# A change to a kernel

A Trainium2 kernel in Tile for eight cores. Each change is traced through the code before it is run; then its result is given, and at the end why.

## The inputs

From the reference program:

~~~python
kernel_name = 'mk_adaln_d1_jaxref_r8_90efab'
~~~

The reference program's inputs, by name, type and shape, before any split over the cores:

~~~text
L0_attn_x: bfloat16 [4, 1024, 128]
L0_attn_conv_w: bfloat16 [128, 1, 4]
L0_attn_conv_b: bfloat16 [128]
L0_attn_x_proj_dt_w: bfloat16 [64, 128]
L0_attn_dt_proj_w: bfloat16 [128, 64]
L0_attn_dt_proj_b: bfloat16 [128]
L0_attn_B_proj_w: bfloat16 [16, 128]
L0_attn_C_proj_w: bfloat16 [16, 128]
L0_attn_A_log: bfloat16 [128, 16]
L0_attn_D_param: bfloat16 [128]
L0_ffn_gate_w: bfloat16 [8, 128]
L0_ffn_gate_b: bfloat16 [8]
L0_ffn_w1: bfloat16 [8, 128, 176]
L0_ffn_b1: bfloat16 [8, 176]
L0_ffn_w3: bfloat16 [8, 128, 176]
L0_ffn_b3: bfloat16 [8, 176]
L0_ffn_w2: bfloat16 [8, 176, 128]
L0_ffn_b2: bfloat16 [8, 128]
L0_ffn_sw1: bfloat16 [128, 176]
L0_ffn_sb1: bfloat16 [176]
L0_ffn_sw3: bfloat16 [128, 176]
L0_ffn_sb3: bfloat16 [176]
L0_ffn_sw2: bfloat16 [176, 128]
L0_ffn_sb2: bfloat16 [128]
L0_c: bfloat16 [4, 128]
L0_wmod: bfloat16 [128, 768]
~~~

## The kernel

This version passes the check below.

~~~python
import ml_dtypes
import numpy as np
import concourse.bass as bass
import concourse.tile as tile
from concourse import mybir
from concourse.libnrt import (
    PhysicalAddress,
    get_dma_mask_from_physical,
    logical_to_physical_core_id,
)
F32 = mybir.dt.float32
F32R = mybir.dt.float32r
I32 = mybir.dt.int32
BF16 = mybir.dt.bfloat16
ACT = mybir.ActivationFunctionType
ALU = mybir.AluOpType
AX = mybir.AxisListType
POOL = mybir.EngineType.Pool
P = 128
NT = 4
T = 512
G = 16
E = 8
HP = 192
BP = {1, 3, 5, 7, 9, 11, 13}
HP_ = {0, 2, 4, 6, 8, 10, 12}
def input_shard_spec():
    return {
        "L0_attn_x": (("core_a", "core_b"), None, None),
        "L0_c": (("core_a", "core_b"), None),
    }
def _constants():
    ident = np.eye(P)
    sel = np.broadcast_to(np.array([0.0, 1.0]), (P, 2))
    return np.concatenate([ident, sel], axis=1).astype(ml_dtypes.bfloat16)
def _route(arm, rank):
    src = int(arm) % 128
    lg = arm.logical - arm.logical % 8 + rank
    dst = logical_to_physical_core_id(lg, arm.node_id_4, trn_type="TRN2")
    pa = PhysicalAddress.from_phys(dst, node_id=arm.node_id_4)
    return pa, get_dma_mask_from_physical(src, dst)
def kernel(tc, ins, outs):
    nc = tc.nc
    I = {k.replace("L0_attn_", "a_").replace("L0_ffn_", "f_").replace("L0_", ""): v[tuple(slice(None) for _ in v.shape)] for k, v in ins.items()}
    out = outs[0]
    const_d = nc.inline_tensor(_constants(), name="const_tab")
    with (
        tc.sbuf_pool(name="const", bufs=1) as cp,
        tc.sbuf_pool(name="work", bufs=1) as wp,
        tc.sbuf_pool(name="scan", bufs=4) as sp,
        tc.psum_pool(name="psum", bufs=7) as pp,
        tc.psum_pool(name="psum_y", bufs=1) as py,
    ):
        carry = [cp.tile([P, 1], BF16, name=f"carry{q}") for q in range(G)]
        gather = cp.tile([P, 8, T], BF16, name="gather")
        for cq in carry:
            nc.vector.memset(cq[:], 0.0)
        nc.gpsimd.memset(gather[:], 0.0)
        with tc.collective(
            replica_groups=[list(range(8))], shared_outs=[*(cq[:] for cq in carry), gather[:]], sems=G + 2
        ) as cc:
            _body(tc, nc, I, out, const_d, cp, wp, sp, pp, py, carry, gather, cc)
def _body(tc, nc, I, out, const_d, cp, wp, sp, pp, py, carry, gather, cc):
    def ps(shape, dt=F32):
        return pp.tile(shape, dt, name="ps", tag="ps")
    x = I["a_x"]
    pid_sp = nc.sync.partition_id()
    pid_v = nc.vector.partition_id()
    tok0 = nc.sync.snap((pid_sp % 2) * T)
    for arm in tc.SwitchCoreId([POOL]):
        me = arm.logical % 8
        cc.wait_entry_barrier(synchronizes=[gather[:], *(cq[:] for cq in carry)])
        if me % 2:
            n = bin(_route(arm, me - 1)[1]).count("1")
            for q in range(G):
                cc.wait_inc(cc.sems[q], n, acquire=[carry[q][:]])
    const = cp.tile([P, 128 + 2], BF16, name="const")
    x_sb = cp.tile([P, NT, P], BF16, name="x_sb")
    xh = cp.tile([P, P], BF16, name="xh")
    colb = cp.tile([P, 4], BF16, name="colb")
    rows = cp.tile([40, P], BF16, name="rows")
    wmod = cp.tile([P, 6 * P], BF16, name="wmod")
    convw = cp.tile([P, 4], BF16, name="convw")
    wx = cp.tile([64, P], BF16, name="wx")
    wdt = cp.tile([P, 64], BF16, name="wdt")
    alog = cp.tile([P, 16], BF16, name="alog")
    nc.vector.memset(xh[:], 1.0)
    nc.sync.dma_start(out=x_sb[:], in_=x[0, bass.ds(tok0, T), :].rearrange("(p j) d -> p j d", j=NT))
    nc.scalar.dma_start(out=const[:], in_=const_d[:, :])
    nc.sync.dma_start(out=xh[0:3, :], in_=x[0, 509:512, :])
    nc.scalar.dma_start(out=colb[:, 0:1], in_=I["c"][0, :].unsqueeze(1))
    nc.sync.dma_start(out=wmod[:], in_=I["wmod"][:, :])
    nc.scalar.dma_start(out=rows[0:16, :], in_=I["a_B_proj_w"][:, :])
    nc.sync.dma_start(out=convw[:], in_=I["a_conv_w"][:, 0, :])
    nc.scalar.dma_start(out=rows[16:32, :], in_=I["a_C_proj_w"][:, :])
    nc.gpsimd.dma_start(out=colb[:, 1:2], in_=I["a_conv_b"].unsqueeze(1))
    nc.gpsimd.dma_start(out=colb[:, 2:3], in_=I["a_dt_proj_b"].unsqueeze(1))
    nc.gpsimd.dma_start(out=colb[:, 3:4], in_=I["a_D_param"].unsqueeze(1))
    nc.sync.dma_start(out=wx[:], in_=I["a_x_proj_dt_w"][:, :])
    nc.sync.dma_start(out=wdt[:], in_=I["a_dt_proj_w"][:, :])
    nc.sync.dma_start(out=alog[:], in_=I["a_A_log"][:, :])
    nc.sync.dma_start(out=rows[32:40, :], in_=I["f_gate_w"][:, :])
    gateb = cp.tile([P, E], BF16, name="gateb")
    w1m = cp.tile([P, E + 1, P], BF16, name="w1m")
    w3m = cp.tile([P, E + 1, P], BF16, name="w3m")
    w1r = cp.tile([P, E + 1, 64], BF16, name="w1r")
    w3r = cp.tile([P, E + 1, 64], BF16, name="w3r")
    w2m = cp.tile([P, E + 1, P], BF16, name="w2m")
    w2r = cp.tile([P, 5, P], BF16, name="w2r")
    b13 = cp.tile([E + 1, 2, HP], BF16, name="b13")
    b2 = cp.tile([E + 1, P], BF16, name="b2")
    nc.gpsimd.memset(w1r[:], 0.0)
    nc.gpsimd.memset(w3r[:], 0.0)
    nc.gpsimd.memset(w2r[:], 0.0)
    nc.gpsimd.memset(b13[:], 0.0)
    ident = const[:, 0:128]
    sel = const[:, 128:130]
    identf = cp.tile([P, P], F32, name="identf")
    nc.vector.tensor_copy(identf[:], ident)
    identr = cp.tile([P, P], F32R, name="identr")
    nc.vector.tensor_copy(identr[:], ident)
    mask = cp.tile([P, 1], F32, name="mask")
    half_v = nc.vector.snap(pid_v % 2)
    nc.vector.tensor_copy(mask[:], sel[:, bass.ds(half_v, 1)])
    def rstd_of(mv, n, name):
        v = wp.tile([P, n], F32, name=name + "v")
        nc.vector.tensor_scalar(v[:], mv[:, :, 1], 1e-5, None, ALU.add)
        r = wp.tile([P, n], F32, name=name)
        sh = wp.tile([P, n], I32, name=name + "i")
        nc.vector.tensor_scalar(sh[:], v[:].bitcast(I32), 1, None, ALU.logical_shift_right)
        nc.vector.tensor_scalar(r[:].bitcast(I32), sh[:], -1, 0x5F3759DF, ALU.mult, ALU.add)
        t = wp.tile([P, n], F32, name=name + "t")
        for _ in range(3):
            nc.vector.scalar_tensor_tensor(t[:], r[:], -0.5, r[:], ALU.mult, ALU.mult)
            nc.vector.tensor_tensor(t[:], t[:], v[:], ALU.mult)
            nc.vector.scalar_tensor_tensor(r[:], t[:], 1.5, r[:], ALU.add, ALU.mult)
        return r
    st = wp.tile([P, 5, 6], F32, name="st")
    mv = wp.tile([P, 5, 2], F32, name="mv")
    for j in range(5):
        src = x_sb[:, j, :] if j < 4 else xh[:]
        nc.vector.bn_stats(st[:, j, :], src)
        nc.vector.bn_aggr(mv[:, j, :], st[:, j, :])
    r1 = rstd_of(mv, 5, "r1")
    z = wp.tile([P, 5, P], F32R, name="z")
    for j in range(5):
        src = x_sb[:, j, :] if j < 4 else xh[:]
        nc.vector.tensor_scalar(z[:, j, :], src, mv[:, j, 0:1], r1[:, j : j + 1], ALU.subtract, ALU.mult)
    sc = wp.tile([P, 4], F32, name="sc")
    s3 = wp.tile([P, 3], BF16, name="s3")
    nc.scalar.activation(sc[:, 0:1], colb[:, 0:1], ACT.Silu)
    nc.vector.tensor_copy(s3[:, 0:1], sc[:, 0:1])
    nc.vector.tensor_tensor(sc[:, 1:2], sc[:, 0:1], s3[:, 0:1], ALU.subtract)
    nc.vector.tensor_copy(s3[:, 1:2], sc[:, 1:2])
    nc.vector.tensor_tensor(s3[:, 2:3], sc[:, 1:2], s3[:, 1:2], ALU.subtract)
    mod_ps = ps([P, 5, 3])
    for i in range(5):
        nc.tensor.matmul(mod_ps[:, i, :], wmod[:, i * P : (i + 1) * P], s3[:], start=True, stop=True)
    mod = cp.tile([P, 5], F32, name="mod")
    nc.vector.tensor_reduce(mod[:], mod_ps[:], AX.X, ALU.add)
    sca1 = cp.tile([P, 2], F32, name="sca1")
    nc.vector.tensor_scalar(sca1[:, 0:1], mod[:, 1:2], 1.0, None, ALU.add)
    nc.vector.tensor_scalar(sca1[:, 1:2], mod[:, 4:5], 1.0, None, ALU.add)
    zT = ps([P, NT, P])
    for j in range(NT):
        nc.tensor.matmul(zT[:, j, :], z[:, j, :], identr[:], start=True, stop=True)
    zhT = ps([P, 4])
    nc.tensor.matmul(zhT[:], z[0:4, 4, :], identr[0:4, 0:4], start=True, stop=True)
    hT = cp.tile([P, T + 4], F32R, name="hT")
    nc.scalar.activation(
        hT[:, 4 : T + 4].rearrange("p (c j) -> p j c", j=NT), zT[:], ACT.Identity, bias=mod[:, 0:1], scale=sca1[:, 0:1]
    )
    hh = wp.tile([P, 3], F32, name="hh")
    nc.vector.tensor_scalar(hh[:], zhT[:, 0:3], sca1[:, 0:1], mod[:, 0:1], ALU.mult, ALU.add)
    nc.vector.tensor_scalar(hT[:, 1:4], hh[:], mask[:], None, ALU.mult)
    cols = cp.tile([P, 4], F32, name="cols")
    nc.vector.tensor_copy(cols[:], colb[:])
    conv_b, dt_b, d_col = (cols[:, i : i + 1] for i in (1, 2, 3))
    convf = wp.tile([P, 4], F32, name="convf")
    nc.vector.tensor_copy(convf[:], convw[:])
    diagc = cp.tile([P, 4, P], F32R, name="diagc")
    for k in range(4):
        nc.vector.tensor_scalar(diagc[:, k, :], identf[:], convf[:, k : k + 1], None, ALU.mult)
    wdt_ps = ps([64, P], BF16)
    nc.tensor.transpose(wdt_ps[:], wdt[:], ident)
    wdtT = wp.tile([64, P], BF16, name="wdtT")
    nc.vector.tensor_copy(wdtT[:], wdt_ps[:])
    m_ps = ps([P, P])
    nc.tensor.matmul(m_ps[:], wx[:], wdtT[:], start=True, stop=True)
    mg = cp.tile([P, P], F32R, name="mg")
    nc.vector.tensor_copy(mg[:], m_ps[:])
    rows_ps = ps([P, 40], BF16)
    nc.tensor.transpose(rows_ps[:], rows[:], ident[0:40, 0:40])
    bcT = cp.tile([P, 32], F32R, name="bcT")
    nc.vector.tensor_copy(bcT[:], rows_ps[:, 0:32])
    gateT = cp.tile([P, E], BF16, name="gateT")
    nc.vector.tensor_copy(gateT[:], rows_ps[:, 32:40])
    def clamp(dst, src, shape, name):
        sg = wp.tile(shape, F32, name=name + "_s")
        nc.vector.tensor_scalar(sg[:], src, 0.0, 2.0, ALU.is_ge, ALU.mult)
        nc.vector.tensor_scalar(sg[:], sg[:], -1.0, None, ALU.add)
        ab = wp.tile(shape, F32, name=name + "_a")
        nc.vector.tensor_tensor(ab[:], src, sg[:], ALU.mult)
        nc.vector.scalar_tensor_tensor(dst, ab[:], 0.25, sg[:], ALU.max, ALU.mult)
    ga = cp.tile([P, 1], F32, name="ga")
    clamp(ga[:], mod[:, 2:3], [P, 1], "ga")
    cv = ps([P, T])
    for k in range(4):
        nc.tensor.matmul(cv[:], diagc[:, k, :], hT[:, 1 + k : 1 + k + T], start=(k == 0), stop=(k == 3))
    xc = cp.tile([P, T], F32R, name="xc")
    nc.scalar.activation(xc[:], cv[:], ACT.Silu, bias=conv_b)
    dt = cp.tile([P, T], F32, name="dt")
    u = cp.tile([P, T], BF16, name="u")
    rp = ps([P, T])
    nc.tensor.matmul(rp[:], mg[:], xc[:], start=True, stop=True)
    bc_ps = ps([P, NT, 32])
    for j in range(NT):
        nc.tensor.matmul(bc_ps[:, j, :], xc[:, j * P : (j + 1) * P], bcT[:], start=True, stop=True)
    bc = cp.tile([P, NT, 32], BF16, name="bc")
    nc.vector.tensor_copy(bc[:], bc_ps[:])
    nc.scalar.activation(dt[:], rp[:], ACT.Softplus, bias=dt_b)
    nA = cp.tile([P, G], F32, name="nA")
    nc.scalar.activation(nA[:], alog[:], ACT.Exp)
    nc.vector.tensor_scalar(nA[:], nA[:], -1.0, None, ALU.mult)
    nc.vector.scalar_tensor_tensor(u[:], xc[:], ga[:], dt[:], ALU.mult, ALU.mult)
    acc = py.tile([P, NT, P], F32, name="acc")
    prod = {}
    def bcast(n):
        t = ps([P, 2, T], BF16)
        for i in range(2):
            for j in range(NT):
                nc.tensor.transpose(
                    t[:, i, j * P : (j + 1) * P], bc[:, j, 16 * i + n : 16 * i + n + 1].to_broadcast([P, P]), ident
                )
        a = sp.tile([P, T], BF16, name="a")
        nc.scalar.activation(a[:], dt[:], ACT.Exp, scale=nA[:, n : n + 1])
        b = sp.tile([P, T], BF16, name="b")
        if n in BP:
            tb = sp.tile([P, T], BF16, name="tb")
            nc.scalar.copy(tb[:], t[:, 0, :])
            nc.gpsimd.tensor_tensor(b[:], u[:], tb[:], ALU.mult)
        else:
            nc.vector.tensor_tensor(b[:], u[:], t[:, 0, :], ALU.mult)
        if n in HP_:
            tcc = sp.tile([P, T], BF16, name="tcc")
            nc.scalar.copy(tcc[:], t[:, 1, :])
            cb = tcc[:]
        else:
            cb = t[:, 1, :]
        prod[n] = (a, b, cb)
    hs = {}
    def scan(n):
        a, b, _ = prod[n]
        h = sp.tile([P, T], BF16, name="h")
        nc.vector.tensor_tensor_scan(h[:], a[:], b[:], carry[n][:], ALU.mult, ALU.add)
        hs[n] = h
        for arm in tc.SwitchCoreId([POOL]):
            me = arm.logical % 8
            if me % 2 == 0:
                pa, m = _route(arm, me + 1)
                cc.remote_dma(
                    carry[n][:],
                    h[:, T - 1 : T],
                    remote_sem=cc.sems[n],
                    pid=pa.pnc,
                    routing_id=pa.rid,
                    dma_engine_mask=m,
                )
    def combine(n):
        hc = sp.tile([P, T], BF16, name="hc")
        eng = nc.gpsimd if n in HP_ else nc.vector
        eng.tensor_tensor(hc[:], hs[n][:], prod[n][2], ALU.mult)
        for j in range(NT):
            nc.tensor.matmul(acc[:, j, :], hc[:, j::NT], ident, start=False, stop=False, skip_group_check=True)
    bcast(0)
    bcast(1)
    diagd = cp.tile([P, P], F32R, name="diagd")
    dga = cp.tile([P, 1], F32, name="dga")
    nc.gpsimd.tensor_tensor(dga[:], ga[:], d_col, ALU.mult)
    nc.gpsimd.tensor_scalar(diagd[:], identf[:], dga[:], None, ALU.mult)
    nc.tensor.matmul(
        acc[:], ident, x_sb[:].rearrange("p j d -> p (j d)"), start=True, stop=False, skip_group_check=True
    )
    for j in range(NT):
        nc.tensor.matmul(acc[:, j, :], xc[:, j::NT], diagd[:], start=False, stop=False, skip_group_check=True)
    for n in range(G):
        if n + 2 < G:
            bcast(n + 2)
        scan(n)
        if n:
            combine(n - 1)
    combine(G - 1)
    nc.sync.dma_start(out=gateb[:], in_=I["f_gate_b"].unsqueeze(0).to_broadcast([P, E]))
    for i, n in ((0, "1"), (1, "3")):
        wm, wr = (w1m, w1r) if i == 0 else (w3m, w3r)
        wv, sv = I["f_w" + n].rearrange("e d h -> d e h"), I["f_sw" + n]
        nc.sync.dma_start(out=wm[:, E, :], in_=sv[:, 0:P])
        nc.sync.dma_start(out=wr[:, E, 0:48], in_=sv[:, P:176])
        nc.sync.dma_start(out=wm[:, 0:E, :], in_=wv[:, :, 0:P])
        nc.sync.dma_start(out=wr[:, 0:E, 0:48], in_=wv[:, :, P:176])
        nc.sync.dma_start(out=b13[0:E, i, 0:176], in_=I["f_b" + n][:, :])
        nc.sync.dma_start(out=b13[E : E + 1, i, 0:176], in_=I["f_sb" + n].unsqueeze(0))
    nc.sync.dma_start(out=w2m[:, 0:E, :], in_=I["f_w2"][:, 0:P, :].rearrange("e h d -> h e d"))
    nc.sync.dma_start(out=w2m[:, E, :], in_=I["f_sw2"][0:P, :])
    w2v = I["f_w2"].rearrange("(q i) h d -> q i h d", i=2)
    for i in range(2):
        nc.sync.dma_start(
            out=w2r[i * 64 : i * 64 + 48, 0:4, :], in_=w2v[:, i, P:176, :].rearrange("q h d -> h q d")
        )
    nc.sync.dma_start(out=w2r[0:48, 4, :], in_=I["f_sw2"][P:176, :])
    nc.sync.dma_start(out=b2[0:E, :], in_=I["f_b2"][:, :])
    nc.sync.dma_start(out=b2[E : E + 1, :], in_=I["f_sb2"].unsqueeze(0))
    gb_ps = ps([P, P])
    for i in range(3):
        nc.tensor.matmul(
            gb_ps[:], s3[:, i : i + 1].to_broadcast([P, P]), wmod[:, 5 * P :], start=(i == 0), stop=(i == 2)
        )
    gb = cp.tile([P, P], BF16, name="gb")
    clamp(gb[:], gb_ps[:], [P, P], "gb")
    st2 = wp.tile([P, NT, 6], F32, name="st2")
    mv2 = wp.tile([P, NT, 2], F32, name="mv2")
    for j in range(NT):
        nc.vector.bn_stats(st2[:, j, :], acc[:, j, :])
        nc.vector.bn_aggr(mv2[:, j, :], st2[:, j, :])
    r2 = rstd_of(mv2, NT, "r2")
    z2 = wp.tile([P, NT, P], BF16, name="z2")
    for j in range(NT):
        nc.vector.tensor_scalar(z2[:, j, :], acc[:, j, :], mv2[:, j, 0:1], r2[:, j : j + 1], ALU.subtract, ALU.mult)
    z2T = ps([P, NT, P], BF16)
    for j in range(NT):
        nc.tensor.transpose(z2T[:, j, :], z2[:, j, :], ident)
    h2 = cp.tile([P, T], BF16, name="h2")
    nc.vector.tensor_scalar(
        h2[:], z2T[:].rearrange("p j c -> p (j c)"), sca1[:, 1:2], mod[:, 3:4], ALU.mult, ALU.add
    )
    lg = ps([P, NT, E])
    for j in range(NT):
        nc.tensor.matmul(lg[:, j, :], h2[:, j * P : (j + 1) * P], gateT[:], start=True, stop=True)
    mx = wp.tile([P, NT], F32, name="mx")
    nc.vector.tensor_reduce(mx[:], lg[:], AX.X, ALU.max)
    ex = wp.tile([P, NT, E], F32, name="ex")
    nc.vector.tensor_tensor(ex[:], lg[:], mx[:].unsqueeze(2).to_broadcast([P, NT, E]), ALU.subtract)
    nc.scalar.activation(ex[:], ex[:], ACT.Exp)
    sm = wp.tile([P, NT], F32, name="sm")
    nc.vector.tensor_reduce(sm[:], ex[:], AX.X, ALU.add)
    nc.vector.reciprocal(sm[:], sm[:])
    nc.vector.tensor_tensor(ex[:], ex[:], sm[:].unsqueeze(2).to_broadcast([P, NT, E]), ALU.mult)
    bi = wp.tile([P, NT, E], F32, name="bi")
    nc.vector.tensor_tensor(bi[:], ex[:], gateb[:].unsqueeze(1).to_broadcast([P, NT, E]), ALU.add)
    top = wp.tile([P, NT, 8], F32, name="top")
    for j in range(NT):
        nc.vector.max(top[:, j, :], bi[:, j, :])
    nc.vector.tensor_tensor(bi[:], bi[:], top[:, :, 1:2].to_broadcast([P, NT, E]), ALU.is_ge)
    rw = cp.tile([P, NT, E + 2], BF16, name="rw")
    nc.vector.memset(rw[:], 1.0)
    nc.vector.tensor_tensor(rw[:, :, 0:E], ex[:], bi[:], ALU.mult)
    nc.gpsimd.tensor_tensor(w2m[:], w2m[:], gb[:].unsqueeze(1).to_broadcast([P, E + 1, P]), ALU.mult)
    nc.gpsimd.tensor_tensor(w2r[:], w2r[:], gb[:].unsqueeze(1).to_broadcast([P, 5, P]), ALU.mult)
    nc.gpsimd.tensor_tensor(b2[:], b2[:], gb[0 : E + 1, :], ALU.mult)
    bT = ps([P, 4, 10], BF16)
    bmain = cp.tile([P, 2, 10], F32, name="bmain")
    brem = cp.tile([P, 2, 5], F32, name="brem")
    for i in range(2):
        nc.tensor.transpose(bT[:, i, 0:9], b13[:, i, 0:128], ident[0:9, 0:9])
        for hf in range(2):
            nc.tensor.transpose(bT[64 * hf : 64 * hf + 64, 2 + i, 0:9], b13[:, i, 128:192], ident[0:9, 0:9])
    nc.vector.tensor_copy(bmain[:, :, 0:9], bT[:, 0:2, 0:9])
    nc.vector.tensor_copy(brem[0:64, :, :], bT[0:64, 2:4, 0:9:2])
    nc.vector.tensor_copy(brem[64:128, :, 0:4], bT[64:128, 2:4, 1:9:2])
    rwT_ps = ps([E + 1, NT, P], BF16)
    for j in range(NT):
        nc.tensor.transpose(rwT_ps[:, j, :], rw[:, j, 0 : E + 1], ident)
    rwT = wp.tile([E + 1, T], BF16, name="rwT")
    nc.vector.tensor_copy(rwT[:], rwT_ps[:].rearrange("p j c -> p (j c)"))
    for j in range(NT):
        nc.tensor.matmul(
            acc[:, j, :], rwT[:, j * P : (j + 1) * P], b2[:], start=False, stop=False, skip_group_check=True
        )
    units = [("m", E), ("r", 4)] + [("m", e) for e in range(E)] + [("r", q) for q in range(4)]
    for n, (kind, k) in enumerate(units):
        if kind == "m":
            m = P
            l1, l3 = w1m[:, k, :], w3m[:, k, :]
            c1, c3 = bmain[:, 0, k : k + 1], bmain[:, 1, k : k + 1]
            l2 = w2m[:, k, :]
        elif k < 4:
            m = P
            l1, l3 = (w[:, 2 * k : 2 * k + 2, :].rearrange("p e h -> p (e h)") for w in (w1r, w3r))
            c1, c3 = brem[:, 0, k : k + 1], brem[:, 1, k : k + 1]
            l2 = w2r[:, k, :]
        else:
            m = 64
            l1, l3 = w1r[:, E, :], w3r[:, E, :]
            c1, c3 = brem[0:64, 0, 4:5], brem[0:64, 1, 4:5]
            l2 = w2r[0:64, 4, :]
        g1 = ps([P, T])
        nc.tensor.matmul(g1[0:m, :], l1, h2[:], start=True, stop=True)
        g3 = ps([P, T])
        nc.tensor.matmul(g3[0:m, :], l3, h2[:], start=True, stop=True)
        g3s = sp.tile([P, T], BF16, name="g3s")
        nc.scalar.activation(g3s[0:m, :], g3[0:m, :], ACT.Identity, bias=c3)
        pr = sp.tile([P, T], BF16, name="pr")
        nc.vector.scalar_tensor_tensor(pr[0:m, :], g1[0:m, :], c1, g3s[0:m, :], ALU.add, ALU.mult)
        s = sp.tile([P, T], BF16, name="s")
        nc.scalar.activation(s[0:m, :], pr[0:m, :], ACT.Silu)
        if (kind, k) not in (("m", E), ("r", 4)):
            rb = ps([P, T], BF16)
            for j in range(NT):
                cs = slice(j * P, (j + 1) * P)
                if kind == "m":
                    nc.tensor.transpose(rb[:, cs], rw[:, j, k : k + 1].to_broadcast([P, P]), ident)
                else:
                    for hf in range(2):
                        nc.tensor.transpose(
                            rb[64 * hf : 64 * hf + 64, cs],
                            rw[:, j, 2 * k + hf : 2 * k + hf + 1].to_broadcast([P, 64]),
                            ident,
                        )
            s2 = sp.tile([P, T], BF16, name="s2")
            nc.vector.tensor_tensor(s2[:], s[:], rb[:], ALU.mult)
            s = s2
        for j in range(NT):
            nc.tensor.matmul(
                acc[:, j, :],
                s[0:m, j * P : (j + 1) * P],
                l2,
                start=False,
                stop=(n == len(units) - 1),
                skip_group_check=True,
            )
    o = cp.tile([P, T], BF16, name="o")
    nc.vector.tensor_copy(o[:, 0:256], acc[:, 0:2, :].rearrange("p j d -> p (j d)"))
    nc.scalar.copy(o[:, 256:512], acc[:, 2:4, :].rearrange("p j d -> p (j d)"))
    for arm in tc.SwitchCoreId([POOL]):
        me = arm.logical % 8
        if me:
            pa, m = _route(arm, 0)
            cc.remote_dma(
                gather[:, me, :], o[:], remote_sem=cc.sems[G + me % 2], pid=pa.pnc, routing_id=pa.rid, dma_engine_mask=m
            )
        else:
            for k in range(2):
                n = sum(bin(_route(arm, r)[1]).count("1") for r in range(2 - k, 8, 2))
                cc.wait_inc(cc.sems[G + k], n, acquire=[gather[:, r, :] for r in range(2 - k, 8, 2)])
    ov = out[:, :, :].rearrange("b (s p j) d -> p b s (j d)", s=2, j=NT)
    gv = gather[:].rearrange("p (b s) f -> p b s f", s=2)
    nc.sync.dma_start(out=ov[:, 0, 0, :], in_=o[:])
    nc.sync.dma_start(out=ov[:, 1:4, 0, :], in_=gv[:, 1:4, 0, :])
    nc.sync.dma_start(out=ov[:, :, 1, :], in_=gv[:, :, 1, :])
~~~

## The check

Each version is built for the chip and then run in the instruction-level simulator with its race detector on. The run must end, and the outputs must be finite and agree with the reference within bounds. A version can fail by a data race, a semaphore race, a deadlock, NaN or inf, wrong values, a read of memory that it has not written, or a refusal by the build. The simulator fills memory that was never written with NaN and refuses most reads of bytes that still belong to an earlier tile. Tile gives a tile its slot at its first write; tiles of one tag take their slots in the order in which the code first writes them, while other ready work may be reordered; a deadlock over slots is found when the kernel is built.

## Change 1, to the kernel above

~~~diff
--- before.py
+++ after.py
@@ -22,13 +22,22 @@
 G = 16
 E = 8
 HP = 192
-BP = {1, 3, 5, 7, 9, 11, 13}
-HP_ = {0, 2, 4, 6, 8, 10, 12}
+BP = {1, 2, 4, 5, 7, 8, 10, 11, 13}
+HP_ = {0, 1, 3, 4, 6, 7, 9, 10, 12}
 def input_shard_spec():
     return {
         "L0_attn_x": (("core_a", "core_b"), None, None),
         "L0_c": (("core_a", "core_b"), None),
     }
+GD = {3, 6, 9}
+SPOOL = {2, 4, 5, 7, 8, 10}
+SEGS = []
+for _e in range(E):
+    _r = 48 * _e
+    while _r < 48 * (_e + 1):
+        _n = min(48 * (_e + 1), (_r // P + 1) * P) - _r
+        SEGS.append((_r // P, _r % P, _e, _r - 48 * _e, _n))
+        _r += _n
 def _constants():
     ident = np.eye(P)
     sel = np.broadcast_to(np.array([0.0, 1.0]), (P, 2))
@@ -48,19 +57,21 @@
         tc.sbuf_pool(name="const", bufs=1) as cp,
         tc.sbuf_pool(name="work", bufs=1) as wp,
         tc.sbuf_pool(name="scan", bufs=4) as sp,
+        tc.sbuf_pool(name="ffn", bufs=8) as fp,
         tc.psum_pool(name="psum", bufs=7) as pp,
         tc.psum_pool(name="psum_y", bufs=1) as py,
     ):
         carry = [cp.tile([P, 1], BF16, name=f"carry{q}") for q in range(G)]
-        gather = cp.tile([P, 8, T], BF16, name="gather")
+        gather = [cp.tile([P, 8, 256], BF16, name=f"gather{k}") for k in range(2)]
         for cq in carry:
             nc.vector.memset(cq[:], 0.0)
-        nc.gpsimd.memset(gather[:], 0.0)
+        for g in gather:
+            nc.gpsimd.memset(g[:], 0.0)
         with tc.collective(
-            replica_groups=[list(range(8))], shared_outs=[*(cq[:] for cq in carry), gather[:]], sems=G + 2
+            replica_groups=[list(range(8))], shared_outs=[*(cq[:] for cq in carry), *(g[:] for g in gather)], sems=G + 4
         ) as cc:
-            _body(tc, nc, I, out, const_d, cp, wp, sp, pp, py, carry, gather, cc)
-def _body(tc, nc, I, out, const_d, cp, wp, sp, pp, py, carry, gather, cc):
+            _body(tc, nc, I, out, const_d, cp, wp, sp, fp, pp, py, carry, gather, cc)
+def _body(tc, nc, I, out, const_d, cp, wp, sp, fp, pp, py, carry, gather, cc):
     def ps(shape, dt=F32):
         return pp.tile(shape, dt, name="ps", tag="ps")
     x = I["a_x"]
@@ -69,7 +80,7 @@
     tok0 = nc.sync.snap((pid_sp % 2) * T)
     for arm in tc.SwitchCoreId([POOL]):
         me = arm.logical % 8
-        cc.wait_entry_barrier(synchronizes=[gather[:], *(cq[:] for cq in carry)])
+        cc.wait_entry_barrier(synchronizes=[*(g[:] for g in gather), *(cq[:] for cq in carry)])
         if me % 2:
             n = bin(_route(arm, me - 1)[1]).count("1")
             for q in range(G):
@@ -84,35 +95,40 @@
     wx = cp.tile([64, P], BF16, name="wx")
     wdt = cp.tile([P, 64], BF16, name="wdt")
     alog = cp.tile([P, 16], BF16, name="alog")
+    warm = cp.tile([P, T], BF16, name="warm")
+    nc.vector.memset(warm[:], 0.0)
     nc.vector.memset(xh[:], 1.0)
+    eps = cp.tile([P, 1], F32, name="eps")
+    nc.vector.memset(eps[:], 1e-5)
+    def warm_up(k):
+        d = ps([P, T])
+        for _ in range(k):
+            nc.tensor.matmul(d[:], warm[:, 0:P], warm[:], start=True, stop=True)
+    warm_up(10)
+    nc.scalar.dma_start(out=xh[0:3, :], in_=x[0, 509:512, :])
+    nc.scalar.dma_start(out=const[:], in_=const_d[:, :])
+    nc.scalar.dma_start(out=colb[:, 0:1], in_=I["c"][0, :].unsqueeze(1))
     nc.sync.dma_start(out=x_sb[:], in_=x[0, bass.ds(tok0, T), :].rearrange("(p j) d -> p j d", j=NT))
-    nc.scalar.dma_start(out=const[:], in_=const_d[:, :])
-    nc.sync.dma_start(out=xh[0:3, :], in_=x[0, 509:512, :])
-    nc.scalar.dma_start(out=colb[:, 0:1], in_=I["c"][0, :].unsqueeze(1))
+    nc.sync.dma_start(out=alog[:], in_=I["a_A_log"][:, :])
     nc.sync.dma_start(out=wmod[:], in_=I["wmod"][:, :])
-    nc.scalar.dma_start(out=rows[0:16, :], in_=I["a_B_proj_w"][:, :])
     nc.sync.dma_start(out=convw[:], in_=I["a_conv_w"][:, 0, :])
-    nc.scalar.dma_start(out=rows[16:32, :], in_=I["a_C_proj_w"][:, :])
-    nc.gpsimd.dma_start(out=colb[:, 1:2], in_=I["a_conv_b"].unsqueeze(1))
-    nc.gpsimd.dma_start(out=colb[:, 2:3], in_=I["a_dt_proj_b"].unsqueeze(1))
-    nc.gpsimd.dma_start(out=colb[:, 3:4], in_=I["a_D_param"].unsqueeze(1))
+    nc.sync.dma_start(out=colb[:, 1:2], in_=I["a_conv_b"].unsqueeze(1))
+    nc.sync.dma_start(out=colb[:, 2:3], in_=I["a_dt_proj_b"].unsqueeze(1))
+    nc.sync.dma_start(out=colb[:, 3:4], in_=I["a_D_param"].unsqueeze(1))
     nc.sync.dma_start(out=wx[:], in_=I["a_x_proj_dt_w"][:, :])
     nc.sync.dma_start(out=wdt[:], in_=I["a_dt_proj_w"][:, :])
-    nc.sync.dma_start(out=alog[:], in_=I["a_A_log"][:, :])
+    nc.sync.dma_start(out=rows[0:16, :], in_=I["a_B_proj_w"][:, :])
+    nc.sync.dma_start(out=rows[16:32, :], in_=I["a_C_proj_w"][:, :])
     nc.sync.dma_start(out=rows[32:40, :], in_=I["f_gate_w"][:, :])
     gateb = cp.tile([P, E], BF16, name="gateb")
     w1m = cp.tile([P, E + 1, P], BF16, name="w1m")
     w3m = cp.tile([P, E + 1, P], BF16, name="w3m")
-    w1r = cp.tile([P, E + 1, 64], BF16, name="w1r")
-    w3r = cp.tile([P, E + 1, 64], BF16, name="w3r")
+    w1r = cp.tile([P, 9 * 48], BF16, name="w1r")
+    w3r = cp.tile([P, 9 * 48], BF16, name="w3r")
     w2m = cp.tile([P, E + 1, P], BF16, name="w2m")
-    w2r = cp.tile([P, 5, P], BF16, name="w2r")
-    b13 = cp.tile([E + 1, 2, HP], BF16, name="b13")
+    w2r = cp.tile([P, 4, P], BF16, name="w2r")
+    brow = cp.tile([1, 2, 9 * 176], BF16, name="brow")
     b2 = cp.tile([E + 1, P], BF16, name="b2")
-    nc.gpsimd.memset(w1r[:], 0.0)
-    nc.gpsimd.memset(w3r[:], 0.0)
-    nc.gpsimd.memset(w2r[:], 0.0)
-    nc.gpsimd.memset(b13[:], 0.0)
     ident = const[:, 0:128]
     sel = const[:, 128:130]
     identf = cp.tile([P, P], F32, name="identf")
@@ -122,33 +138,30 @@
     mask = cp.tile([P, 1], F32, name="mask")
     half_v = nc.vector.snap(pid_v % 2)
     nc.vector.tensor_copy(mask[:], sel[:, bass.ds(half_v, 1)])
+    sc = wp.tile([P, 4], F32, name="sc")
+    nc.scalar.activation(sc[:, 0:1], colb[:, 0:1], ACT.Silu)
+    nc.scalar.preload_act_table_set("natural_log_exp_and_others")
     def rstd_of(mv, n, name):
         v = wp.tile([P, n], F32, name=name + "v")
-        nc.vector.tensor_scalar(v[:], mv[:, :, 1], 1e-5, None, ALU.add)
+        nc.scalar.activation(v[:], mv[:, :, 1], ACT.Ln, bias=eps[:])
         r = wp.tile([P, n], F32, name=name)
-        sh = wp.tile([P, n], I32, name=name + "i")
-        nc.vector.tensor_scalar(sh[:], v[:].bitcast(I32), 1, None, ALU.logical_shift_right)
-        nc.vector.tensor_scalar(r[:].bitcast(I32), sh[:], -1, 0x5F3759DF, ALU.mult, ALU.add)
-        t = wp.tile([P, n], F32, name=name + "t")
-        for _ in range(3):
-            nc.vector.scalar_tensor_tensor(t[:], r[:], -0.5, r[:], ALU.mult, ALU.mult)
-            nc.vector.tensor_tensor(t[:], t[:], v[:], ALU.mult)
-            nc.vector.scalar_tensor_tensor(r[:], t[:], 1.5, r[:], ALU.add, ALU.mult)
+        nc.scalar.activation(r[:], v[:], ACT.Exp, scale=-0.5)
         return r
     st = wp.tile([P, 5, 6], F32, name="st")
     mv = wp.tile([P, 5, 2], F32, name="mv")
-    for j in range(5):
+    for j in (4, 0, 1, 2, 3):
         src = x_sb[:, j, :] if j < 4 else xh[:]
         nc.vector.bn_stats(st[:, j, :], src)
         nc.vector.bn_aggr(mv[:, j, :], st[:, j, :])
     r1 = rstd_of(mv, 5, "r1")
+    nA = cp.tile([P, G], F32, name="nA")
+    nc.scalar.activation(nA[:], alog[:], ACT.Exp)
+    nc.scalar.preload_act_table_set("silu_and_others")
     z = wp.tile([P, 5, P], F32R, name="z")
     for j in range(5):
         src = x_sb[:, j, :] if j < 4 else xh[:]
         nc.vector.tensor_scalar(z[:, j, :], src, mv[:, j, 0:1], r1[:, j : j + 1], ALU.subtract, ALU.mult)
-    sc = wp.tile([P, 4], F32, name="sc")
     s3 = wp.tile([P, 3], BF16, name="s3")
-    nc.scalar.activation(sc[:, 0:1], colb[:, 0:1], ACT.Silu)
     nc.vector.tensor_copy(s3[:, 0:1], sc[:, 0:1])
     nc.vector.tensor_tensor(sc[:, 1:2], sc[:, 0:1], s3[:, 0:1], ALU.subtract)
     nc.vector.tensor_copy(s3[:, 1:2], sc[:, 1:2])
@@ -167,14 +180,14 @@
     zhT = ps([P, 4])
     nc.tensor.matmul(zhT[:], z[0:4, 4, :], identr[0:4, 0:4], start=True, stop=True)
     hT = cp.tile([P, T + 4], F32R, name="hT")
-    nc.scalar.activation(
-        hT[:, 4 : T + 4].rearrange("p (c j) -> p j c", j=NT), zT[:], ACT.Identity, bias=mod[:, 0:1], scale=sca1[:, 0:1]
-    )
+    hv = hT[:, 4 : T + 4].rearrange("p (c j) -> p j c", j=NT)
+    nc.scalar.activation(hv, zT[:], ACT.Identity, bias=mod[:, 0:1], scale=sca1[:, 0:1])
     hh = wp.tile([P, 3], F32, name="hh")
     nc.vector.tensor_scalar(hh[:], zhT[:, 0:3], sca1[:, 0:1], mod[:, 0:1], ALU.mult, ALU.add)
     nc.vector.tensor_scalar(hT[:, 1:4], hh[:], mask[:], None, ALU.mult)
     cols = cp.tile([P, 4], F32, name="cols")
     nc.vector.tensor_copy(cols[:], colb[:])
+    nc.vector.tensor_scalar(nA[:], nA[:], -1.0, None, ALU.mult)
     conv_b, dt_b, d_col = (cols[:, i : i + 1] for i in (1, 2, 3))
     convf = wp.tile([P, 4], F32, name="convf")
     nc.vector.tensor_copy(convf[:], convw[:])
@@ -204,6 +217,13 @@
         nc.vector.scalar_tensor_tensor(dst, ab[:], 0.25, sg[:], ALU.max, ALU.mult)
     ga = cp.tile([P, 1], F32, name="ga")
     clamp(ga[:], mod[:, 2:3], [P, 1], "ga")
+    gb_ps = ps([P, P])
+    for i in range(3):
+        nc.tensor.matmul(
+            gb_ps[:], s3[:, i : i + 1].to_broadcast([P, P]), wmod[:, 5 * P :], start=(i == 0), stop=(i == 2)
+        )
+    gb = cp.tile([P, P], BF16, name="gb")
+    clamp(gb[:], gb_ps[:], [P, P], "gb")
     cv = ps([P, T])
     for k in range(4):
         nc.tensor.matmul(cv[:], diagc[:, k, :], hT[:, 1 + k : 1 + k + T], start=(k == 0), stop=(k == 3))
@@ -219,21 +239,19 @@
     bc = cp.tile([P, NT, 32], BF16, name="bc")
     nc.vector.tensor_copy(bc[:], bc_ps[:])
     nc.scalar.activation(dt[:], rp[:], ACT.Softplus, bias=dt_b)
-    nA = cp.tile([P, G], F32, name="nA")
-    nc.scalar.activation(nA[:], alog[:], ACT.Exp)
-    nc.vector.tensor_scalar(nA[:], nA[:], -1.0, None, ALU.mult)
+    nc.scalar.preload_act_table_set("natural_log_exp_and_others")
     nc.vector.scalar_tensor_tensor(u[:], xc[:], ga[:], dt[:], ALU.mult, ALU.mult)
     acc = py.tile([P, NT, P], F32, name="acc")
     prod = {}
     def bcast(n):
+        a = sp.tile([P, T], BF16, name="a")
+        nc.scalar.activation(a[:], dt[:], ACT.Exp, scale=nA[:, n : n + 1])
         t = ps([P, 2, T], BF16)
         for i in range(2):
             for j in range(NT):
                 nc.tensor.transpose(
                     t[:, i, j * P : (j + 1) * P], bc[:, j, 16 * i + n : 16 * i + n + 1].to_broadcast([P, P]), ident
                 )
-        a = sp.tile([P, T], BF16, name="a")
-        nc.scalar.activation(a[:], dt[:], ACT.Exp, scale=nA[:, n : n + 1])
         b = sp.tile([P, T], BF16, name="b")
         if n in BP:
             tb = sp.tile([P, T], BF16, name="tb")
@@ -295,52 +313,118 @@
         wm, wr = (w1m, w1r) if i == 0 else (w3m, w3r)
         wv, sv = I["f_w" + n].rearrange("e d h -> d e h"), I["f_sw" + n]
         nc.sync.dma_start(out=wm[:, E, :], in_=sv[:, 0:P])
-        nc.sync.dma_start(out=wr[:, E, 0:48], in_=sv[:, P:176])
+        nc.sync.dma_start(out=wr[:, 384:432], in_=sv[:, P:176])
         nc.sync.dma_start(out=wm[:, 0:E, :], in_=wv[:, :, 0:P])
-        nc.sync.dma_start(out=wr[:, 0:E, 0:48], in_=wv[:, :, P:176])
-        nc.sync.dma_start(out=b13[0:E, i, 0:176], in_=I["f_b" + n][:, :])
-        nc.sync.dma_start(out=b13[E : E + 1, i, 0:176], in_=I["f_sb" + n].unsqueeze(0))
+        nc.sync.dma_start(out=wr[:, 0:384].rearrange("p (e h) -> p e h", e=E), in_=wv[:, :, P:176])
+        nc.sync.dma_start(out=brow[:, i, 0 : 8 * 176], in_=I["f_b" + n].rearrange("e h -> (e h)").unsqueeze(0))
+        nc.sync.dma_start(out=brow[:, i, 8 * 176 :], in_=I["f_sb" + n].unsqueeze(0))
     nc.sync.dma_start(out=w2m[:, 0:E, :], in_=I["f_w2"][:, 0:P, :].rearrange("e h d -> h e d"))
     nc.sync.dma_start(out=w2m[:, E, :], in_=I["f_sw2"][0:P, :])
-    w2v = I["f_w2"].rearrange("(q i) h d -> q i h d", i=2)
-    for i in range(2):
-        nc.sync.dma_start(
-            out=w2r[i * 64 : i * 64 + 48, 0:4, :], in_=w2v[:, i, P:176, :].rearrange("q h d -> h q d")
-        )
-    nc.sync.dma_start(out=w2r[0:48, 4, :], in_=I["f_sw2"][P:176, :])
+    nc.gpsimd.memset(w2r[:, 3, :], 0.0)
+    nc.sync.dma_start(out=w2r[0:48, 3, :], in_=I["f_sw2"][P:176, :])
+    for q, p0, e, i0, k in SEGS:
+        nc.sync.dma_start(out=w2r[p0 : p0 + k, q, :], in_=I["f_w2"][e, P + i0 : P + i0 + k, :])
     nc.sync.dma_start(out=b2[0:E, :], in_=I["f_b2"][:, :])
     nc.sync.dma_start(out=b2[E : E + 1, :], in_=I["f_sb2"].unsqueeze(0))
-    gb_ps = ps([P, P])
-    for i in range(3):
-        nc.tensor.matmul(
-            gb_ps[:], s3[:, i : i + 1].to_broadcast([P, P]), wmod[:, 5 * P :], start=(i == 0), stop=(i == 2)
-        )
-    gb = cp.tile([P, P], BF16, name="gb")
-    clamp(gb[:], gb_ps[:], [P, P], "gb")
+    nc.gpsimd.tensor_tensor(w2m[:], w2m[:], gb[:].unsqueeze(1).to_broadcast([P, E + 1, P]), ALU.mult)
+    nc.gpsimd.tensor_tensor(w2r[:], w2r[:], gb[:].unsqueeze(1).to_broadcast([P, 4, P]), ALU.mult)
+    nc.gpsimd.tensor_tensor(b2[:], b2[:], gb[0 : E + 1, :], ALU.mult)
+    bc_cols = ps([P, 2, 13])
+    one = ident[0:1, 0:1]
+    bcol = cp.tile([P, 2, 13], F32, name="bcol")
+    rrow = cp.tile([1, 2, 9, 48], BF16, name="rrow")
+    nc.gpsimd.tensor_copy(rrow[:], brow[:].rearrange("p i (e h) -> p i e h", e=9)[:, :, :, P:176])
+    rr = rrow[:].rearrange("p i e h -> p i (e h)")
+    for i in range(2):
+        for e in range(9):
+            nc.tensor.matmul(bc_cols[:, i, e : e + 1], brow[:, i, e * 176 : e * 176 + P], one, start=True, stop=True)
+        for q in range(4):
+            m = P if q < 3 else 48
+            nc.tensor.matmul(bc_cols[0:m, i, 9 + q : 10 + q], rr[:, i, q * P : q * P + m], one, start=True, stop=True)
+    nc.vector.tensor_copy(bcol[:, :, 0:12], bc_cols[:, :, 0:12])
+    nc.vector.tensor_copy(bcol[0:48, :, 12:13], bc_cols[0:48, :, 12:13])
     st2 = wp.tile([P, NT, 6], F32, name="st2")
     mv2 = wp.tile([P, NT, 2], F32, name="mv2")
     for j in range(NT):
         nc.vector.bn_stats(st2[:, j, :], acc[:, j, :])
         nc.vector.bn_aggr(mv2[:, j, :], st2[:, j, :])
     r2 = rstd_of(mv2, NT, "r2")
-    z2 = wp.tile([P, NT, P], BF16, name="z2")
-    for j in range(NT):
-        nc.vector.tensor_scalar(z2[:, j, :], acc[:, j, :], mv2[:, j, 0:1], r2[:, j : j + 1], ALU.subtract, ALU.mult)
+    warm_up(6)
+    nmr = wp.tile([P, NT], F32, name="nmr")
+    nc.vector.scalar_tensor_tensor(nmr[:], mv2[:, :, 0], -1.0, r2[:], ALU.mult, ALU.mult)
+    z2 = [wp.tile([P, P], BF16, name=f"z2{j}") for j in range(NT)]
+    for j in range(NT):
+        if j % 2 == 0:
+            nc.vector.tensor_scalar(
+                z2[j][:], acc[:, j, :], mv2[:, j, 0:1], r2[:, j : j + 1], ALU.subtract, ALU.mult
+            )
+        else:
+            nc.scalar.activation(
+                z2[j][:], acc[:, j, :], ACT.Identity, bias=nmr[:, j : j + 1], scale=r2[:, j : j + 1]
+            )
     z2T = ps([P, NT, P], BF16)
     for j in range(NT):
-        nc.tensor.transpose(z2T[:, j, :], z2[:, j, :], ident)
+        nc.tensor.transpose(z2T[:, j, :], z2[j][:], ident)
     h2 = cp.tile([P, T], BF16, name="h2")
     nc.vector.tensor_scalar(
         h2[:], z2T[:].rearrange("p j c -> p (j c)"), sca1[:, 1:2], mod[:, 3:4], ALU.mult, ALU.add
     )
+    units = [8, 12, 0, 1, 2, 3, 4, 5, 6, 7, 9, 10, 11]
+    parts = {}
+    def front(i):
+        k = units[i]
+        m = 48 if k == 12 else P
+        if k < 9:
+            l1, l3 = w1m[:, k, :], w3m[:, k, :]
+        else:
+            q = k - 9
+            l1, l3 = w1r[:, q * P : q * P + m], w3r[:, q * P : q * P + m]
+        g3 = ps([P, T])
+        nc.tensor.matmul(g3[0:m, :], l3, h2[:], start=True, stop=True)
+        g1 = ps([P, T])
+        nc.tensor.matmul(g1[0:m, :], l1, h2[:], start=True, stop=True)
+        g3s = sp.tile([P, T], BF16, name="g3s")
+        if i in GD:
+            nc.vector.tensor_scalar(g3s[0:m, :], g3[0:m, :], bcol[0:m, 1, k : k + 1], None, ALU.add)
+        else:
+            nc.scalar.activation(g3s[0:m, :], g3[0:m, :], ACT.Identity, bias=bcol[0:m, 1, k : k + 1])
+        pr = sp.tile([P, T], BF16, name="pr")
+        nc.vector.scalar_tensor_tensor(
+            pr[0:m, :], g1[0:m, :], bcol[0:m, 0, k : k + 1], g3s[0:m, :], ALU.add, ALU.mult
+        )
+        parts[i] = pr
+    def back(i):
+        k = units[i]
+        m = 48 if k == 12 else P
+        s = fp.tile([P, T], BF16, name="s")
+        nc.scalar.activation(s[0:m, :], parts[i][0:m, :], ACT.Silu)
+        if i > 1:
+            s2 = fp.tile([P, T], BF16, name="s2")
+            rb = rbm[k][:]
+            eng = nc.gpsimd if i in SPOOL else nc.vector
+            eng.tensor_tensor(s2[:], s[:], rb, ALU.mult)
+            s = s2
+        l2 = w2m[:, k, :] if k < 9 else w2r[0:m, k - 9, :]
+        for j in range(NT):
+            nc.tensor.matmul(
+                acc[:, j, :],
+                s[0:m, j * P : (j + 1) * P],
+                l2,
+                start=False,
+                stop=(i == len(units) - 1),
+                skip_group_check=True,
+            )
     lg = ps([P, NT, E])
     for j in range(NT):
         nc.tensor.matmul(lg[:, j, :], h2[:, j * P : (j + 1) * P], gateT[:], start=True, stop=True)
+    for k in range(2):
+        front(k)
     mx = wp.tile([P, NT], F32, name="mx")
     nc.vector.tensor_reduce(mx[:], lg[:], AX.X, ALU.max)
     ex = wp.tile([P, NT, E], F32, name="ex")
     nc.vector.tensor_tensor(ex[:], lg[:], mx[:].unsqueeze(2).to_broadcast([P, NT, E]), ALU.subtract)
     nc.scalar.activation(ex[:], ex[:], ACT.Exp)
+    nc.scalar.preload_act_table_set("silu_and_others")
     sm = wp.tile([P, NT], F32, name="sm")
     nc.vector.tensor_reduce(sm[:], ex[:], AX.X, ALU.add)
     nc.vector.reciprocal(sm[:], sm[:])
@@ -354,96 +438,53 @@
     rw = cp.tile([P, NT, E + 2], BF16, name="rw")
     nc.vector.memset(rw[:], 1.0)
     nc.vector.tensor_tensor(rw[:, :, 0:E], ex[:], bi[:], ALU.mult)
-    nc.gpsimd.tensor_tensor(w2m[:], w2m[:], gb[:].unsqueeze(1).to_broadcast([P, E + 1, P]), ALU.mult)
-    nc.gpsimd.tensor_tensor(w2r[:], w2r[:], gb[:].unsqueeze(1).to_broadcast([P, 5, P]), ALU.mult)
-    nc.gpsimd.tensor_tensor(b2[:], b2[:], gb[0 : E + 1, :], ALU.mult)
-    bT = ps([P, 4, 10], BF16)
-    bmain = cp.tile([P, 2, 10], F32, name="bmain")
-    brem = cp.tile([P, 2, 5], F32, name="brem")
-    for i in range(2):
-        nc.tensor.transpose(bT[:, i, 0:9], b13[:, i, 0:128], ident[0:9, 0:9])
-        for hf in range(2):
-            nc.tensor.transpose(bT[64 * hf : 64 * hf + 64, 2 + i, 0:9], b13[:, i, 128:192], ident[0:9, 0:9])
-    nc.vector.tensor_copy(bmain[:, :, 0:9], bT[:, 0:2, 0:9])
-    nc.vector.tensor_copy(brem[0:64, :, :], bT[0:64, 2:4, 0:9:2])
-    nc.vector.tensor_copy(brem[64:128, :, 0:4], bT[64:128, 2:4, 1:9:2])
     rwT_ps = ps([E + 1, NT, P], BF16)
     for j in range(NT):
         nc.tensor.transpose(rwT_ps[:, j, :], rw[:, j, 0 : E + 1], ident)
     rwT = wp.tile([E + 1, T], BF16, name="rwT")
     nc.vector.tensor_copy(rwT[:], rwT_ps[:].rearrange("p j c -> p (j c)"))
-    for j in range(NT):
-        nc.tensor.matmul(
-            acc[:, j, :], rwT[:, j * P : (j + 1) * P], b2[:], start=False, stop=False, skip_group_check=True
-        )
-    units = [("m", E), ("r", 4)] + [("m", e) for e in range(E)] + [("r", q) for q in range(4)]
-    for n, (kind, k) in enumerate(units):
-        if kind == "m":
-            m = P
-            l1, l3 = w1m[:, k, :], w3m[:, k, :]
-            c1, c3 = bmain[:, 0, k : k + 1], bmain[:, 1, k : k + 1]
-            l2 = w2m[:, k, :]
-        elif k < 4:
-            m = P
-            l1, l3 = (w[:, 2 * k : 2 * k + 2, :].rearrange("p e h -> p (e h)") for w in (w1r, w3r))
-            c1, c3 = brem[:, 0, k : k + 1], brem[:, 1, k : k + 1]
-            l2 = w2r[:, k, :]
-        else:
-            m = 64
-            l1, l3 = w1r[:, E, :], w3r[:, E, :]
-            c1, c3 = brem[0:64, 0, 4:5], brem[0:64, 1, 4:5]
-            l2 = w2r[0:64, 4, :]
-        g1 = ps([P, T])
-        nc.tensor.matmul(g1[0:m, :], l1, h2[:], start=True, stop=True)
-        g3 = ps([P, T])
-        nc.tensor.matmul(g3[0:m, :], l3, h2[:], start=True, stop=True)
-        g3s = sp.tile([P, T], BF16, name="g3s")
-        nc.scalar.activation(g3s[0:m, :], g3[0:m, :], ACT.Identity, bias=c3)
-        pr = sp.tile([P, T], BF16, name="pr")
-        nc.vector.scalar_tensor_tensor(pr[0:m, :], g1[0:m, :], c1, g3s[0:m, :], ALU.add, ALU.mult)
-        s = sp.tile([P, T], BF16, name="s")
-        nc.scalar.activation(s[0:m, :], pr[0:m, :], ACT.Silu)
-        if (kind, k) not in (("m", E), ("r", 4)):
-            rb = ps([P, T], BF16)
+    rbm = {}
+    for k in (0, 1, 2, 3, 4, 5, 6, 7, 9, 10, 11):
+        rbm[k] = cp.tile([P, T], BF16, name=f"rb{k}")
+    for k in range(E):
+        nc.sync.dma_start(out=rbm[k][:], in_=rwT[k : k + 1, :].unsqueeze(1).to_broadcast([1, P, T]))
+    for q, p0, e, i0, n in SEGS:
+        nc.sync.dma_start(out=rbm[9 + q][p0 : p0 + n, :], in_=rwT[e : e + 1, :].unsqueeze(1).to_broadcast([1, n, T]))
+    for i in range(len(units)):
+        if i + 2 < len(units):
+            front(i + 2)
+        back(i)
+        if i == 2:
             for j in range(NT):
-                cs = slice(j * P, (j + 1) * P)
-                if kind == "m":
-                    nc.tensor.transpose(rb[:, cs], rw[:, j, k : k + 1].to_broadcast([P, P]), ident)
-                else:
-                    for hf in range(2):
-                        nc.tensor.transpose(
-                            rb[64 * hf : 64 * hf + 64, cs],
-                            rw[:, j, 2 * k + hf : 2 * k + hf + 1].to_broadcast([P, 64]),
-                            ident,
-                        )
-            s2 = sp.tile([P, T], BF16, name="s2")
-            nc.vector.tensor_tensor(s2[:], s[:], rb[:], ALU.mult)
-            s = s2
-        for j in range(NT):
-            nc.tensor.matmul(
-                acc[:, j, :],
-                s[0:m, j * P : (j + 1) * P],
-                l2,
-                start=False,
-                stop=(n == len(units) - 1),
-                skip_group_check=True,
-            )
-    o = cp.tile([P, T], BF16, name="o")
-    nc.vector.tensor_copy(o[:, 0:256], acc[:, 0:2, :].rearrange("p j d -> p (j d)"))
-    nc.scalar.copy(o[:, 256:512], acc[:, 2:4, :].rearrange("p j d -> p (j d)"))
+                nc.tensor.matmul(
+                    acc[:, j, :], rwT[:, j * P : (j + 1) * P], b2[:], start=False, stop=False, skip_group_check=True
+                )
+    o = [cp.tile([P, 256], BF16, name=f"o{k}") for k in range(2)]
+    nc.vector.tensor_copy(o[0][:], acc[:, 0:2, :].rearrange("p j d -> p (j d)"))
+    nc.scalar.copy(o[1][:], acc[:, 2:4, :].rearrange("p j d -> p (j d)"))
+    gv = [g[:].rearrange("p (b s) f -> p b s f", s=2) for g in gather]
     for arm in tc.SwitchCoreId([POOL]):
         me = arm.logical % 8
         if me:
             pa, m = _route(arm, 0)
-            cc.remote_dma(
-                gather[:, me, :], o[:], remote_sem=cc.sems[G + me % 2], pid=pa.pnc, routing_id=pa.rid, dma_engine_mask=m
-            )
-        else:
             for k in range(2):
-                n = sum(bin(_route(arm, r)[1]).count("1") for r in range(2 - k, 8, 2))
-                cc.wait_inc(cc.sems[G + k], n, acquire=[gather[:, r, :] for r in range(2 - k, 8, 2)])
+                cc.remote_dma(
+                    gather[k][:, me, :],
+                    o[k][:],
+                    remote_sem=cc.sems[G + 2 * k + me % 2],
+                    pid=pa.pnc,
+                    routing_id=pa.rid,
+                    dma_engine_mask=m,
+                )
+        else:
+            for k in range(2):
+                for par in range(2):
+                    rs = range(2 - par, 8, 2)
+                    n = sum(bin(_route(arm, r)[1]).count("1") for r in rs)
+                    cc.wait_inc(cc.sems[G + 2 * k + par], n, acquire=[gather[k][:, r, :] for r in rs])
     ov = out[:, :, :].rearrange("b (s p j) d -> p b s (j d)", s=2, j=NT)
-    gv = gather[:].rearrange("p (b s) f -> p b s f", s=2)
-    nc.sync.dma_start(out=ov[:, 0, 0, :], in_=o[:])
-    nc.sync.dma_start(out=ov[:, 1:4, 0, :], in_=gv[:, 1:4, 0, :])
-    nc.sync.dma_start(out=ov[:, :, 1, :], in_=gv[:, :, 1, :])
+    for k, q in ((0, nc.sync), (1, nc.scalar)):
+        ok = ov[:, :, :, 256 * k : 256 * k + 256]
+        q.dma_start(out=ok[:, 0, 0, :], in_=o[k][:])
+        q.dma_start(out=ok[:, 1:4, 0, :], in_=gv[k][:, 1:4, 0, :])
+        q.dma_start(out=ok[:, :, 1, :], in_=gv[k][:, :, 1, :])
~~~

### Trace

1. Hunks in diff order.
 - `BP`, `HP_`, `GD`, `SPOOL`, `SEGS`: routing of products to engines, plus a segment table.
 - Pool `fp` with bufs=8; `gather` becomes two `[P, 8, 256]` tiles; semaphores go from 18 to 20.
 - `warm`, `eps`, `warm_up`; loads reordered; `w1r`/`w3r`/`w2r` packed; `b13` replaced by `brow`; three weight memsets and the `b13` memset dropped.
 - `rstd_of` by `Ln` and `Exp`; `sc`, `nA` and `gb` moved earlier; table preloads added.
 - `bcast` writes `a` before `t`.
 - New weight loads, gb scaling moved up, `bc_cols`, `bcol`, `rrow`.
 - `z2` split in four; FFN split into `front`/`back`; router rows broadcast by DMA into `rbm`.
 - `o` split; two sends per core; stores on two queues.

2. Does `SEGS` cover everything once? e=0: (0,0,0,0,48). e=1: (0,48,1,0,48). e=2: (0,96,2,0,32), then (1,0,2,32,16). e=3: (1,16), e=4: (1,64), 48 rows each. e=5: (1,112,5,0,16), then (2,0,5,16,32). e=6: (2,32); e=7: (2,80), ending at 128. So 384 rows fill q=0,1,2 exactly. The same table drives `w2r[p0 : p0 + k, q, :]` and `rbm[9 + q][p0 : p0 + n, :]`, so both are fully written.

3. Does dropping the memsets expose unwritten bytes? `w1r` is 432 columns: 0:384 come from the experts and 384:432 from the shared one. `w2r[:, 3, :]` is cleared by `nc.gpsimd.memset(w2r[:, 3, :], 0.0)` before the DMA to rows 0:48, and q=0..2 are filled per step 2, so the gb multiply over `w2r[:]` meets only written bytes. `brow` is filled by 0:1408 and 1408:1584. `b2` is written on all nine rows.

4. Are the bias columns right? `brow[:, i, e * 176 : e * 176 + P]` with K=1 against `one` gives column e. `rrow` takes h=128:176 of nine experts; `rr` is 432 long; q=0..2 read 128 each and q=3 reads 384:432 with m=48. Column 12 has only rows 0:48, and both its copy and its readers use 0:48. Each matmul has start=True; the Trainium skill's PSUM page says this clears bits over the bank but not data, so earlier columns survive. Nothing accumulates there.

5. Engines for the new sets. GpSimd cannot touch PSUM. For n in `BP` Pool multiplies `u` by `tb`, an SBUF copy; for n in `HP_` it multiplies by `tcc`, likewise SBUF. n=2,5,8,11,13,14,15 read `t[:, 1, :]` on Vector. `SPOOL` units multiply `s` and `rb`, both SBUF. In `front`, `pr` takes one PSUM tensor (`g1`) with `g3s` in SBUF. Legal.

6. Scan slots. At trip n=5, t(7), t(6), t(5) and t(4) can live: four of seven banks. `a`, `b`, `tb`, `tcc` have four slots each and at most four live. First trip: bcast(0), bcast(1), then bcast(2). Last: combine(15) alone. No wait needs a later slot.

7. FFN slots. Before `rwT_ps`, `lg` and four front banks give six at worst. `front(i + 2)` precedes `back(i)`, so `pr` i, i+1, i+2 are live: three of four. `warm_up` tiles are written only by matmuls and have no reader; nothing holds their slot past the last one. `gb_ps` and `bc_cols` are each read by Vector soon after. No cycle appears.

8. Do the units match weights, biases and masks? i=0: k=8, `w2m[:, 8, :]`, unweighted. i=1: k=12, m=48, `w2r[0:48, 3, :]`, unweighted. i=2: k=0, `rbm[0]`. Middle i=6: k=4. i=12: k=11, q=2, `w1r[:, 256:384]`, `rbm[11]`, with stop. Every i>1 has m=128, so the full-height `s[:]` is written. `rbm` is bound before the first call of `back`. The b2 term is added once at i==2, after the start=True group opened `acc`.

9. The broadcast DMA: `rwT[k : k + 1, :].unsqueeze(1).to_broadcast([1, P, T])` into `[P, T]`. Could the source be read across partitions? Dim 0 is one partition, the step-0 dim stays inside its row, and the DMA page allows a source to repeat. Counts agree: 1·128·512 against 128·512; a segment has 1·n·512 on each side. The ranks differ, and whether the builder compares shapes is not printed. This stays a small build risk.

10. `acc` is read on Vector (j even) and Scalar (j odd) while forming `z2`: one bank, two engines. A collision would be an error on the chip, but both belong to one tile, and Tile serialises two engines on one bank of a tensor. `back(0)` writes `acc` after those reads, a tracked hazard.

11. Numbers: `Ln(var + eps)` then `Exp(-0.5·)` gives rstd; constant rows of `xh` have variance 0, so ln(1e-5) is finite. The skill puts exp off by up to 165 ULP, far below bf16 rounding. `nmr` = -mean·r matches the Vector form. `nA` is negated before `bcast(0)` uses it. The preloads name sets; the names `natural_log_exp_and_others` is known, `silu_and_others` the Trainium skill does not list.

12. Semaphores at the end. Sender me=3 uses 17 for k=0 and 19 for k=1; me=2 uses 16 and 18. Core 0: par=0 waits on r=2,4,6 at 16/18, par=1 on r=1,3,5,7 at 17/19. Highest index 19 of 20. Each wait demands the full sum and acquires the slots written; slot 0 is never read, as `gv` takes s=0 only for b=1..3.

13. Queue order: Sync's load into `w2r[0:48, 3, :]` waits for Pool's memset, and Pool's later multiplies wait for Sync loads. The memset precedes those multiplies on Pool, so no loop closes. Even cores never wait for odd ones in the scan.

14. Forecast: no fault found. The riskiest new access is the `rbm` broadcast, closed by the segment table covering every row and the one-partition source; what remains is a builder objection to its shape or to a preload name.

Verdict before the run: it passes the check (chance of passing: 79 in 100).

### Result

The version passed the check.

## Why change 1 passed

A near version failed with a data race:

~~~text
concourse.bass_interp.WorkerRaceCondition: Worker process crashed during simulation: 1 (exit code 1)
Worker 1 raised bass_rust.RaceCondition: Multi-core race on gather0_128: prior op issued by core 0, current op issued by core 5 (detected on core 0)
WRITE(gather0_128) without proper synchronization with prior op WRITE(gather0_128) which is core 0 Pool instruction #9, but this WRITE is only synchronized with core 0 Pool instructions through #4.
Prior Instruction I-4803 :  PL Memset wait:S[Pool_sequencer_88]>=1 out=[dt.bfloat16@gather0_128_set:[[2048, 128], [1, 2048]]] mode=Const constant=0  layer=timed_kernel
[cut]
~~~

From that version to this one:

~~~diff
--- before.py
+++ after.py
@@ -66,4 +66,6 @@
         for cq in carry:
             nc.vector.memset(cq[:], 0.0)
+        for g in gather:
+            nc.gpsimd.memset(g[:], 0.0)
         with tc.collective(
             replica_groups=[list(range(8))], shared_outs=[*(cq[:] for cq in carry), *(g[:] for g in gather)], sems=G + 4
@@ -111,7 +113,7 @@
     nc.sync.dma_start(out=wmod[:], in_=I["wmod"][:, :])
     nc.sync.dma_start(out=convw[:], in_=I["a_conv_w"][:, 0, :])
-    nc.gpsimd.dma_start(out=colb[:, 1:2], in_=I["a_conv_b"].unsqueeze(1))
-    nc.gpsimd.dma_start(out=colb[:, 2:3], in_=I["a_dt_proj_b"].unsqueeze(1))
-    nc.gpsimd.dma_start(out=colb[:, 3:4], in_=I["a_D_param"].unsqueeze(1))
+    nc.sync.dma_start(out=colb[:, 1:2], in_=I["a_conv_b"].unsqueeze(1))
+    nc.sync.dma_start(out=colb[:, 2:3], in_=I["a_dt_proj_b"].unsqueeze(1))
+    nc.sync.dma_start(out=colb[:, 3:4], in_=I["a_D_param"].unsqueeze(1))
     nc.sync.dma_start(out=wx[:], in_=I["a_x_proj_dt_w"][:, :])
     nc.sync.dma_start(out=wdt[:], in_=I["a_dt_proj_w"][:, :])
@@ -119,6 +121,4 @@
     nc.sync.dma_start(out=rows[16:32, :], in_=I["a_C_proj_w"][:, :])
     nc.sync.dma_start(out=rows[32:40, :], in_=I["f_gate_w"][:, :])
-    for g in gather:
-        nc.gpsimd.memset(g[:], 0.0)
     gateb = cp.tile([P, E], BF16, name="gateb")
     w1m = cp.tile([P, E + 1, P], BF16, name="w1m")
~~~

The easiest place to break was the clearing of the split gather buffers. Seven peers write into core 0's `gather[k]` by `cc.remote_dma`. Core 1's sends also depend on the carries that core 0 sends it; for the other six, core 5 among them, the entry barrier is the only point in core 0's run that their writes are ordered after. In this version `nc.gpsimd.memset(g[:], 0.0)` stands before `with tc.collective(`, and both halves are named in `cc.wait_entry_barrier(synchronizes=[*(g[:] for g in gather), ...])`. Both halves are also listed in the collective's `shared_outs`, so each core's clear precedes its entry into the barrier, and a peer's send follows it.

The near version put the same memsets in `_body`, after the barrier and after the `rows` loads. Its message names that memset on core 0, Pool instruction #9, against a write from core 5 that is synchronised only with Pool instructions through #4; the core 5 write is likely its send of `o[0]`. The later `cc.wait_inc(..., acquire=...)` could not help: it declares that a semaphore will gain a count, and orders core 0's later accesses to the acquired slots, not an earlier memset against an arriving write.

The rule is the detector's, shown by the message; the order is in the code. The `colb` loads moving queue do not touch gather.

On a chip. No chip run of this version is shown, and a pass in the simulator leaves that open.

The trace in hindsight. The forecast was right. No step tested the deciding place: step 12 checks the gather semaphores and slots, but the order of the memset, the barrier and the sends was not traced, so the pass was reached without closing its main risk.

Step 7 is false in "lg and four front banks give six at worst": `lg` is one and `front(0)` and `front(1)` take two each, so five of seven; `z2T` has been read before them, as `h2` needs it.

The result settles the doubts in steps 9 and 11: the build accepted the `rbm` broadcast shape and the preload names. Both had rested on unprinted builder behaviour.

To carry over. When a buffer that other cores write is split or moved, check that its clearing stands before `with tc.collective(` and that every new piece is listed in that collective's `shared_outs`; a later `wait_inc` does not order the clear against a peer's write.
